# A change to a kernel

A Trainium2 kernel in raw Bass. Each change is traced through the code before it is run; then its result is given, and at the end why.

## The inputs

From the reference program:

~~~python
kernel_name = 'mk_hybrid_d1_jaxref_r8_c911b9'
~~~

The reference program's inputs, by name, type and shape:

~~~text
L0_attn_a_x: float32 [4, 512, 256]
L0_attn_a_norm_w: float32 [256]
L0_attn_a_in_proj_w: float32 [512, 256]
L0_attn_a_conv_w: float32 [4, 256, 256]
L0_attn_a_conv_b: float32 [256]
L0_attn_a_x_proj_w: float32 [96, 256]
L0_attn_a_dt_proj_w: float32 [256, 64]
L0_attn_a_dt_proj_b: float32 [256]
L0_attn_a_A_log: float32 [256, 16]
L0_attn_a_D: float32 [256]
L0_attn_a_out_proj_w: float32 [256, 256]
L0_attn_b_W_in: float32 [256, 1312]
L0_attn_b_A_log: float32 [64]
L0_attn_b_dt_bias: float32 [64]
L0_attn_b_B_norm_bias: float32 [1, 64]
L0_attn_b_C_norm_bias: float32 [1, 64]
L0_attn_b_W_out: float32 [512, 256]
L0_ffn_router_w: float32 [256, 8]
L0_ffn_router_b: float32 [8]
L0_ffn_expert_w: float32 [8, 256, 256]
L0_ffn_expert_b: float32 [8, 256]
L0_ffn_proj_w: float32 [256, 256]
L0_ffn_proj_b: float32 [256]
L0_ffn_norm_w: float32 [256]
~~~

## The kernel

This version passes the check below. Parts that the changes do not touch are left out, as marked.

~~~python
from contextlib import ExitStack
import concourse.bass as bass
import numpy as np
from concourse import mybir
F32 = mybir.dt.float32
BF16 = mybir.dt.bfloat16
F16 = mybir.dt.float16
ALU = mybir.AluOpType
ACT = mybir.ActivationFunctionType
AX = mybir.AxisListType.X
P = 128
NB = 4
T = 512
D = 256
KD = D // P
TB = T // P
NT = NB * TB
LN_EPS = 1e-5
class Chain:
    def __init__(self, eng, sem, per):
        self.eng, self.sem, self.per, self.base, self.k = eng, sem, per, 0, 0
# ... lines 22 to 37 left out
def phase_mamba(nc, x_res, ident, w, x_dram, load_later, bias, split):
    NS, R = 16, 64
# ... lines 40 to 42 left out
    with ExitStack() as ctx:
        def sb(name, shape, dt=F32):
            return ctx.enter_context(nc.sbuf_tensor("m_" + name, shape, dt))
        def ps(name, shape):
            return ctx.enter_context(nc.psum_tensor("m_" + name, shape, F32))
        def sem(name):
            return ctx.enter_context(nc.semaphore("m_" + name))
# ... lines 50 to 76 left out
        rest = sb("rest", [2 * 2 * NS, T])
# ... lines 78 to 93 left out
        front = [ps(f"front{j}", [P, T]) for j in range(2)]
        yps = ps("yps", [P, KD, T])
# ... lines 96 to 124 left out
        s_sz = sem("sz_ready")
# ... lines 126 to 141 left out
        s_g = sem("g_ready")
# ... lines 143 to 147 left out
        def is_first(b):
            return isinstance(b, int) and b == 0
# ... lines 150 to 152 left out
        def _(sp):
# ... lines 154 to 158 left out
            def rows(dst, src, sem):
# ... lines 160 to 177 left out
        def _(pool):
# ... lines 179 to 200 left out
            def residual(b, rows):
                pool.wait_ge(s_xn, b + 1)
                pool.wait_ge(s_h, b + 1)
                nc.gpsimd.tensor_tensor(rows, rows, xn[:], ALU.add).then_inc(s_res, 1)
# ... lines 205 to 223 left out
        def _(pe):
            def transposes(b):
                pe.wait_ge(s_h, b + 1)
                for k in range(KD):
                    if is_first(b):
                        pass
                    elif is_second(b):
                        pe.wait_ge(s_spin, b)
                        pe.wait_ge(s_sz, KD * b)
# ... lines 233 to 238 left out
            def in_proj(b, m, use, col, read, count):
                pe.wait_ge(s_hT, KD * (b + 1))
                pe.wait_ge(read, count)
# ... lines 242 to 267 left out
            def dt_proj(b):
                pe.wait_ge(s_dlow, b + 1)
                pe.wait_ge(s_sz, KD * b + 1)
# ... lines 271 to 305 left out
            def out_proj(b, fronts):
                pe.wait_ge(s_g, b + 1)
                pe.wait_ge(s_spin, fronts)
                pe.wait_ge(s_sz, KD * fronts)
# ... lines 310 to 356 left out
        def _(act):
# ... lines 358 to 364 left out
            def take_xc(b, k):
                act.wait_ge(s_full, full(b, XC + k))
                nc.scalar.activation(xc[:, k, CT - 1:], front[(XC + k) % 2][:], ACT.Copy).then_inc(s_xc, 1)
            def take_z(b, k):
                act.wait_ge(s_full, full(b, Z[k]))
                nc.scalar.activation(sz[:, b % 2, k, :], front[Z[k] % 2][:], ACT.Silu).then_inc(s_sz, 1)
# ... lines 371 to 376 left out
            def take_dlow(b):
                act.wait_ge(s_full, full(b, DBC))
                nc.scalar.activation(dlow[:], front[DBC % 2][0:R, :], ACT.Copy).then_inc(s_dlow, 1)
            def softplus(b):
                act.wait_ge(s_spin, b + 1)
                nc.scalar.activation(sp_e[:], sp_in[:], ACT.Exp).then_inc(s_spe, 1)
# ... lines 383 to 409 left out
            nc.scalar.activation(a_exp[:], a_log[:], ACT.Exp).then_inc(s_ae, 1)
# ... lines 411 to 416 left out
        def _(dve):
# ... lines 418 to 478 left out
            def gate(b):
# ... lines 480 to 485 left out
                dve.wait_ge(s_sz, KD * (b + 1))
                nc.vector.tensor_tensor(g, y2[:], sz[:, b % 2], ALU.mult).then_inc(s_g, 1)
            def add_output(b):
                dve.wait_ge(s_res, b + 1)
                for j in range(KD):
                    dve.wait_ge(s_o, KD * b + j + 1)
                    rows = x_res[:, bass.ds(TB * b + 2 * j, 2), :]
                    nc.vector.tensor_tensor(rows, rows, front[1 - j][:].rearrange("p (t d) -> p t d", t=2),
                                            ALU.add).then_inc(s_xo, 1)
# ... lines 495 to 543 left out
class FfnBiases:
    def __init__(self, nc, ctx, w):
# ... lines 546 to 550 left out
        self.loaded = ctx.enter_context(nc.semaphore("biases_loaded"))
# ... lines 552 to 585 left out
class FfnWeights:
    def __init__(self, nc, ctx, w, signals, kept, turn):
        E, EB = w["router_w"].shape[1], signals.EB
        self.w, self.signals, self.kept, self.turn = w, signals, kept, turn
        def sb(name, shape, dt=F32):
            return ctx.enter_context(nc.sbuf_tensor(f"f{turn}_{name}", shape, dt))
# ... lines 592 to 603 left out
class ExpertSplit:
    def __init__(self, nc, ctx, weights, scale, bias):
# ... lines 606 to 608 left out
        def sb(name, shape):
            return ctx.enter_context(nc.sbuf_tensor("split_" + name, shape, F32))
        def sem(name):
            return ctx.enter_context(nc.semaphore("split_" + name))
# ... lines 613 to 653 left out
        self.bank = bank
    def take_total(self, dve, bank):
        dve.wait_ge(self.s_sum, 1)
        self.nc.vector.tensor_reduce(self.total[:], bank[:, 0:self.NB_], AX, ALU.add).then_inc(self.s_step, 1)
# ... lines 658 to 686 left out
def phase_ffn(nc, x_res, ident, bias, weights, scale, load_now, tag):
# ... lines 688 to 694 left out
    with ExitStack() as ctx:
        def sb(name, shape, dt=F32):
            return ctx.enter_context(nc.sbuf_tensor(tag + name, shape, dt))
        def ps(name, shape):
            return ctx.enter_context(nc.psum_tensor(tag + name, shape, F32))
# ... lines 700 to 703 left out
        before = sb("before", [P, E, E])
# ... lines 705 to 714 left out
        zT = sb("zT", [P, 2, KD, P])
# ... lines 716 to 746 left out
        s_zT = sem("zT_ready")
# ... lines 748 to 761 left out
        s_y = sem("y_ready")
# ... lines 763 to 765 left out
        def is_first(t):
            return isinstance(t, int) and t == 0
# ... lines 768 to 811 left out
        def _(pe):
            def turn_z(tile, q):
                pe.wait_ge(s_z, tile + 1)
                if not is_first(tile):
                    pe.wait_ge(s_zT, tile)
# ... lines 817 to 819 left out
            def router(tile, q):
                pe.wait_ge(s_zT, tile + 1)
# ... lines 822 to 845 left out
            def project(tile, q):
                pe.wait_ge(s_cT, tile + 1)
                if not is_first(tile):
                    pe.wait_ge(s_y, tile)
# ... lines 850 to 880 left out
        def _(act):
            def take_zT(tile, q):
                act.wait_ge(s_zt, tile + 1)
                nc.scalar.activation(zh[:, q], zps[:], ACT.Copy, scale=scale.Z_UP)
                nc.scalar.activation(zT[:, q], zps[:], ACT.Copy).then_inc(s_zT, 1)
# ... lines 886 to 889 left out
            def silu(tile, q, j):
# ... lines 891 to 893 left out
                nc.scalar.activation(s[:, q, EB * j:EB * (j + 1), :].rearrange("p e n -> p (e n)"),
                                     hps[:, j, :], ACT.Silu, scale=scale.back[:]).then_inc(s_s, 1)
            def take_cT(tile, q):
                act.wait_ge(s_ct, tile + 1)
                nc.scalar.activation(cT[:, q], cps[:], ACT.Copy).then_inc(s_cT, 1)
            def square(tile, q):
                act.wait_ge(s_y, tile + 1)
# ... lines 901 to 927 left out
        def _(dve):
# ... lines 929 to 970 left out
            def rest_of_z(tile, q):
                dve.wait_ge(s_zT, tile + 1)
# ... lines 973 to 992 left out
            def add_input(tile, q, t):
                dve.wait_ge(s_o, tile + 1)
                nc.vector.tensor_tensor(y[:, q, :], ops[:], z[:, t, :], ALU.add).then_inc(s_y, 1)
            def finish(tile, q):
# ... lines 997 to 1001 left out
                nc.vector.tensor_tensor(x_res[:, tile, :], x_res[:, tile, :], o[:, q, :], ALU.add)
            def group(g, last):
# ... lines 1004 to 1008 left out
                for t in range(TB):
                    tile, q = TB * g + t, t % 2
                    ahead = not (last and t == TB - 1)
# ... lines 1012 to 1014 left out
                    if t == TB - 2 and not last:
# ... lines 1016 to 1029 left out
                if last:
# ... lines 1031 to 1047 left out
class SsdWeights:
    def __init__(self, nc, ctx, w):
        self.w = w
        H, DI, NS = w["A_log"].shape[0], w["W_out"].shape[0], w["B_norm_bias"].shape[1]
        self.w_in = ctx.enter_context(nc.sbuf_tensor("s_w_in", [P, KD, w["W_in"].shape[1]], F32))
        self.w_out = ctx.enter_context(nc.sbuf_tensor("s_w_out", [P, DI // P, D], F32))
        self.row = ctx.enter_context(nc.sbuf_tensor("s_row", [P, 2 * H + 2 * NS], F32))
        self.H, self.NS = H, NS
        self.loaded = ctx.enter_context(nc.semaphore("s_weights_loaded"))
        self.n_loads = 5 + KD
    def load(self, sp):
        w, row, H, NS, loaded = self.w, self.row, self.H, self.NS, self.loaded
        for n, name in enumerate(("A_log", "dt_bias")):
            sp.dma_start(row[:, n * H:(n + 1) * H], w[name].partition_broadcast(P)).then_inc(loaded, 16)
        for n, name in enumerate(("B_norm_bias", "C_norm_bias")):
            sp.dma_start(row[:, 2 * H + n * NS:2 * H + (n + 1) * NS],
# ... lines 1064 to 1067 left out
def phase_ssd(nc, x_res, ident, weights):
    w, w_in, w_out, row = weights.w, weights.w_in, weights.w_out, weights.row
    H = w["A_log"].shape[0]
    DI = w["W_out"].shape[0]
    HP = DI // H
    NS = w["B_norm_bias"].shape[1]
    NR = NS // 2
    Q = 32
    NC = P // Q
    NQ = P // Q
    HG = H // NQ
    NG = DI // P
    ST = NG
    REST = 2 * NS + 2 * H + NR
    BC, DT, LAM, TH = 0, 2 * NS, 2 * NS + H, 2 * NS + 2 * H
# ... lines 1083 to 1085 left out
    with ExitStack() as ctx:
        def sb(name, shape, dt=F32):
            return ctx.enter_context(nc.sbuf_tensor("s_" + name, shape, dt))
        def ps(name, shape):
            return ctx.enter_context(nc.psum_tensor("s_" + name, shape, F32))
        def sem(name):
            return ctx.enter_context(nc.semaphore("s_" + name))
        a_exp = sb("a_exp", [P, H])
        a_neg = sb("a_neg", [P, H])
        nbias = row[:, 2 * H:]
# ... lines 1096 to 1102 left out
        tri_c = sb("tri_c", [P, NC, Q])
        after = sb("after", [P, NC, Q])
        shift = sb("shift", [P, P])
        carry = sb("carry", [P, P])
        rep = sb("rep", [H, DI])
        in_chunk = sb("in_chunk", [P, NC])
        mask_rs = sb("mask_rs", [P, Q])
        mask_st = sb("mask_st", [P, Q])
# ... lines 1111 to 1116 left out
        zT = sb("zT", [P, KD, T])
        rest = sb("rest", [P, TB, REST])
        v = sb("v", [P, TB, H])
        vm = sb("vm", [P, TB, H])
        le = sb("le", [P, TB, H])
        dt = sb("dt", [P, TB, H])
        dtm = sb("dtm", [P, TB])
        th = sb("th", [P, TB, NR])
        pp = sb("pp", [P, TB, H])
        qq = v
        dA = sb("dA", [P, TB, H])
        dA2 = sb("dA2", [P, 2, TB, H])
# ... lines 1129 to 1133 left out
        kk = sb("kk", [P, TB, NR])
        arg = sb("arg", [P, TB, NR])
        aarg = kk
        sn = sb("sn", [P, TB, NR])
        cs = th
        rt = zn[:].rearrange("p t (i r) -> p (t i r)", r=NR).rearrange("p (k t a r) -> p k t a r", k=4, t=TB, a=2)
        br = sb("br", [P, TB, 2, NS])
        cbd = sb("cbd", [P, TB])
        bT = sb("bT", [P, T])
        cT = sb("cT", [P, 2, T])
        cbm = sb("cbm", [P, 2, T])
        bm = sb("bm", [P, 2, TB, NC, NS])
        gw = sb("gw", [P, 2, TB, H])
        ww = sb("ww", [P, 2, TB, H])
        dl = sb("dl", [P, 2, TB, H])
        xg = sb("xg", [P, 2, TB, DI])
        szT = sb("szT", [P, 2, NG, T])
        ecs = sb("ecs", [P, 2, NG, T])
        mst = sb("mst", [P, 2, H, Q])
        xbd = sb("xbd", [P, 2, NC, HG, NQ, HP])
        xw = sb("xw", [P, 2, DI])
        xdl = sb("xdl", [P, 2, DI])
        e = sb("e", [P, ST, NG, P])
        st = sb("st", [P, NG, 2 * NC, NS])
        pT = sb("pT", [P, NC // 2, DI])
        y = sb("y", [P, NG, P])
        y2 = sb("y2", [P, NG, P])
        strict = y2[:, 0, :].rearrange("p (c t) -> p c t", t=Q)
        gT = sb("gT", [P, NG, P])
# ... lines 1163 to 1173 stand in the diff
        s_ae = sem("a_exp_ready")
        s_var = sem("var_ready")
        s_pool = sem("pool_step")
        s_rstd = sem("rstd_ready")
        s_v = sem("vector_front_step")
        s_zn = sem("zn_ready")
        s_f = sem("front_full")
        s_zT = sem("zT_ready")
        s_rest = sem("rest_ready")
# ... lines 1183 to 1190 left out
        s_g = sem("g_ready")
# ... lines 1192 to 1195 left out
        s_xg = sem("xg_ready")
        s_hcs = sem("head_decay_ready")
        s_sz = sem("sz_ready")
        s_ecs = sem("ecs_ready")
# ... lines 1200 to 1202 left out
        s_prep = sem("x_scaled")
# ... lines 1204 to 1208 left out
        s_rs = sem("state_step")
# ... lines 1210 to 1213 left out
        s_t1 = sem("t1_ready")
        s_y = sem("y_ready")
# ... lines 1216 to 1222 left out
        ZT, RE, XP, CUM, QS, WC, BCT, CBT, HC, EC = 0, 2, 6, 11, 12, 13, 17, 18, 19, 20
        ZP = (10, 14, 15, 16)
        NF = 24
        was_read = ([(s_zT, KD, k + 1) for k in range(KD)] + [(s_rest, TB, t + 1) for t in range(TB)] +
                    [(s_xg, TB, t + 1) for t in range(TB)] + [(s_sz, NG, 1), (s_arg, 1, 1), (s_g, 1, 1), (s_dcs, 1, 1)] +
                    [(s_sz, NG, g + 1) for g in range(1, NG)] + [(s_bT, 4, 4), (s_cbm, 1, 1), (s_hcs, 1, 1)] +
                    [(s_ecs, NG, g + 1) for g in range(NG)])
        assert len(was_read) == NF
        block = ctx.enter_context(nc.Block())
        def is_first(n):
# ... lines 1233 to 1240 stand in the diff
        def _(pool):
            done = [0]
            def step(ins):
                done[0] += 1
                ins.then_inc(s_const, 1)
# ... lines 1246 to 1250 left out
            def scales(b):
                chain.begin(b)
                pool.wait_ge(s_var, b + 1)
                chain.link(nc.gpsimd.tensor_tensor(ve[:], mv[:, :, 1], eps[:], ALU.add))
                nc.gpsimd.tensor_tensor(rstd[:], ve[:], half[:, 0:TB], ALU.pow).then_inc(s_rstd, 1)
            def bc_scales(b):
                pool.wait_ge(s_bss, b + 1)
                chain.link(nc.gpsimd.tensor_tensor(bms[:], bss[:], per_ns[:], ALU.mult))
                chain.link(nc.gpsimd.tensor_tensor(bms[:], bms[:], rms_eps[:], ALU.add))
                nc.gpsimd.tensor_tensor(brr[:], bms[:], half[:], ALU.pow).then_inc(s_brr, 1)
            def spread_b(b):
                pool.wait_ge(s_br, b + 1)
                for t in range(TB):
                    ins = nc.gpsimd.tensor_tensor(bm[:, b % 2, t], bc_mid(br[:, t, 0, :], NC),
                                                  bc_last(in_chunk[:], NS), ALU.mult)
                ins.then_inc(s_bm, 1)
            def decay_operand(b, t):
                tile = TB * b + t
                pool.wait_ge(s_qq, b + 1)
                if not (isinstance(tile, int) and tile < 2):
                    pool.wait_ge(s_d, ST * tile - ST)
                nc.gpsimd.tensor_tensor(mst[:, t % 2], bc_last(dA2[:, b % 2, t, :], Q), bc_mid(mask_rs[:], H),
# ... lines 1273 to 1302 left out
            select(tri_c[:], ALU.is_ge, 0, [[Q, NC], [1, Q]], -1)
            select(tri_c[:], ALU.is_ge, 0, [[-Q, NC], [0, Q]], 1)
            select(after[:], ALU.is_gt, 0, [[-Q, NC], [-1, Q]], 1)
            select(after[:], ALU.is_gt, Q, [[Q, NC], [0, Q]], -1)
            select(shift[:], ALU.not_equal, 1, [[1, P]], -1, 1.0)
            select(carry[:], ALU.not_equal, 1 - P, [[1, P]], P, 1.0)
            select(in_chunk[:], ALU.is_ge, 0, [[-Q, NC]], 1)
            select(in_chunk[:], ALU.is_ge, Q - 1, [[Q, NC]], -1)
# ... lines 1311 to 1318 left out
            sequence(0, True)
            with pool.Fori(1, NB - 1) as b:
                sequence(b, True)
            sequence(NB - 1, False)
# ... lines 1323 to 1335 stand in the diff
                for t in range(TB):
                    mm = nc.tensor.transpose(bank[:, t * P:(t + 1) * P], zn[:, t, k * P:(k + 1) * P], ident[:])
                mm.then_inc(s_f, 1)
            def token_proj(b, t, use, cols):
                bank = claim(b, use)
                for k in range(KD):
                    mm = nc.tensor.matmul(bank[:, 0:cols.stop - cols.start], zT[:, k, t * P:(t + 1) * P],
                                          w_in[:, k, cols], start=(k == 0), stop=(k == KD - 1))
                mm.then_inc(s_f, 1)
            def project_rest(b, t):
                if t == 0:
                    pe.wait_ge(s_zT, KD * (b + 1))
                token_proj(b, t, RE + t, slice(2 * DI, 2 * DI + REST))
            def project_x(b, t):
                token_proj(b, t, XP + t, slice(DI, 2 * DI))
            def project_z(b, g):
                bank = claim(b, ZP[g])
                for k in range(KD):
                    mm = nc.tensor.matmul(bank[:], w_in[:, k, g * P:(g + 1) * P], zT[:, k, :],
                                          start=(k == 0), stop=(k == KD - 1))
                mm.then_inc(s_f, 1)
            def sum_angles(b):
                pe.wait_ge(s_qq, b + 1)
                cum = claim(b, CUM)[:, 0:TB * NR].rearrange("p (t n) -> p t n", t=TB)
                nc.tensor.matmul(cum, tri[:], th[:], start=True, stop=False, skip_group_check=True)
                for j in range(TB - 1):
                    mm = nc.tensor.matmul(cum[:, j + 1:, :], ones[:], bc_mid(th[:, j, :], TB - 1 - j),
                                          start=False, stop=(j == TB - 2), skip_group_check=True)
                mm.then_inc(s_f, 1)
            def next_token(b):
                nxt = claim(b, QS)[:, 0:TB * H].rearrange("p (t h) -> p t h", t=TB)
# ... lines 1367 to 1369 left out
            def following_decay(b):
                nc.tensor.matmul(claim(b, WC)[:, 0:TB * H], after[:].rearrange("p c t -> p (c t)"),
                                 dA[:].rearrange("p t h -> p (t h)"), start=True, stop=True).then_inc(s_f, 1)
            def turn_bc(b):
                pe.wait_ge(s_br, b + 1)
                bank = claim(b, BCT)
                for t in range(TB):
                    mm = nc.tensor.transpose(bank[:, t * P:(t + 1) * P], br[:, t].rearrange("p a n -> p (a n)"),
                                             ident[:])
                mm.then_inc(s_f, 1)
            def c_dot_b(b):
                pe.wait_ge(s_bT, 4 * (b + 1))
                bank = claim(b, CBT)
                for t in range(TB):
                    mm = nc.tensor.matmul(bank[:, t * P:(t + 1) * P], bT[:, t * P:(t + 1) * P],
# ... lines 1385 to 1387 left out
            def running_decay(b):
                bank = claim(b, HC)
                for t in range(TB):
                    mm = nc.tensor.matmul(bank[0:H, t * P:(t + 1) * P], dA[:, t, :],
# ... lines 1392 to 1394 left out
            def spread_decay(b, g):
                if g == 0:
                    pe.wait_ge(s_hcs, b + 1)
                nc.tensor.matmul(claim(b, EC + g)[:], rep[:, g * P:(g + 1) * P], bT[0:H, :], start=True,
# ... lines 1399 to 1410 left out
            def decays(tile, t, j):
# ... lines 1412 to 1414 left out
                if not (isinstance(step, int) and step < 2):
                    pe.wait_ge(s_e, step - 1)
                for i in range(NG):
                    hg = NG * j + i
                    mm = nc.tensor.matmul(dps[:, j % 2, i, :],
                                          mst[:, t % 2, hg * NQ:(hg + 1) * NQ, :].rearrange("p h s -> p (h s)"),
                                          tri_c[:].rearrange("p c t -> p (c t)"), start=(i == 0),
# ... lines 1422 to 1443 stand in the diff
                    pe.wait_ge(s_rs, 2 * NC * (2 * tile + pair))
                for i in range(2):
                    g = 2 * pair + i
                    mm = nc.tensor.matmul(sps[:, i].rearrange("p c n -> p (c n)"), xw[:, t % 2, g * P:(g + 1) * P],
                                          bm[:, b % 2, t].rearrange("p c n -> p (c n)"), start=(i == 0),
                                          stop=(i == 1), skip_group_check=True)
# ... lines 1450 to 1462 stand in the diff
                    mm = nc.tensor.transpose(out[:, g * P:(g + 1) * P],
                                             st[:, g, slot:slot + 2, :].rearrange("p c n -> p (c n)"), ident[:])
                mm.then_inc(s_pt, 1)
            def earlier_chunks(b, tile, t):
                pe.wait_ge(s_pT, 2 * (tile + 1))
                for g in range(NG):
                    for pair in range(2):
                        at, n = t * P + pair * 2 * Q, 2 * Q
                        mm = nc.tensor.matmul(ops[:, g, pair * n:(pair + 1) * n], pT[:, pair, g * P:(g + 1) * P],
                                              cT[:, b % 2, at:at + n], start=(g == 0 and pair == 0),
                                              stop=(g == NG - 1 and pair == 1), skip_group_check=True)
                mm.then_inc(s_yo, 1)
            def tail(tile):
                pe.wait_ge(s_y2, tile + 1)
                for g in range(NG):
                    nc.tensor.matmul(mps[:, D:D + 1], y2[:, g, :], ones[:, 0:1], start=(g == 0), stop=(g == NG - 1))
                pe.wait_ge(s_gT, tile + 1)
                for g in range(NG):
                    mm = nc.tensor.matmul(mps[:, 0:D], gT[:, g, :], w_out[:, g, :], start=(g == 0),
                                          stop=(g == NG - 1))
                mm.then_inc(s_tail, 1)
            def sequence(b, ahead):
                for t in range(TB):
                    tile = TB * b + t
                    started = not (is_first(b) and t == 0)
                    for j in range(ST):
                        piece = [pieces.get((ST * t + j, i)) if ahead else None for i in range(2)]
                        if j + 1 < ST:
                            decays(tile, t, j + 1)
# ... lines 1492 to 1498 stand in the diff
                        if j == 1:
                            chunk_states(b, tile, t, 1)
                        if j >= 2:
# ... lines 1502 to 1511 stand in the diff
                        if piece[1]:
                            piece[1](b + 1)
                if not ahead:
                    earlier_tokens(tile, t, ST - 1)
# ... lines 1516 to 1525 left out
                sequence(b, True)
            sequence(NB - 1, False)
        @block.scalar
        def _(act):
# ... lines 1530 to 1541 stand in the diff
                nc.scalar.activation(vm[:], vm[:], ACT.Ln, bias=1.0).then_inc(s_vl, 1)
            def tanh(b):
                chain.begin(b)
                act.wait_ge(s_rest, TB * (b + 1))
# ... lines 1546 to 1552 stand in the diff
                chain.link(nc.scalar.activation(aarg[:], arg[:], ACT.Abs))
# ... lines 1554 to 1567 stand in the diff
                    nc.scalar.activation(cT[half_, b % 2, :].rearrange("p (c i t) -> p c i t", i=2, t=Q)[:, :, i],
                                         bank[NS:2 * NS, :].rearrange("p (c i t) -> p c i t", i=2, t=Q)[:, :, i],
# ... lines 1570 to 1579 stand in the diff
                      (5, 0): lambda b: (tanh(b), take_x(b, 0)), (5, 1): lambda b: take_x(b, 1),
                      (6, 0): exps, (6, 1): lambda b: take_x(b, 2), (7, 0): lambda b: take_x(b, 3),
                      (7, 1): lambda b: take_z(b, 0), (9, 0): chunk_decay,
                      (9, 1): lambda b: (trig(b), take_z(b, 1)),
                      (10, 0): lambda b: take_z(b, 2), (10, 1): lambda b: take_z(b, 3),
# ... lines 1585 to 1587 left out
            def decay(tile, j):
# ... lines 1589 to 1592 left out
                nc.scalar.activation(e[:, j].rearrange("p g t -> p (g t)"),
                                     dps[:, j % 2].rearrange("p g t -> p (g t)"), ACT.Exp).then_inc(s_e, 1)
            def take_prev(tile, pair):
                act.wait_ge(s_pt, 2 * tile + pair + 1)
                if pair == 0 and not is_first(tile):
                    act.wait_ge(s_yo, tile)
                src = (mps, ops[:].rearrange("p g t -> p (g t)"))[pair]
                nc.scalar.activation(pT[:, pair, :], src[:], ACT.Copy).then_inc(s_pT, 1)
            def square(tile):
                act.wait_ge(s_y, tile + 1)
# ... lines 1603 to 1622 left out
            nc.scalar.activation(a_exp[:], row[:, 0:H], ACT.Exp).then_inc(s_ae, 1)
# ... lines 1624 to 1632 left out
        def _(dve):
# ... lines 1634 to 1649 left out
            def raw(b):
                dve.wait_ge(s_rest, TB * (b + 1))
                chain.link(nc.vector.tensor_tensor(v[:], rest[:, :, DT:DT + H], bc_mid(row[:, H:2 * H], TB), ALU.add))
                nc.vector.tensor_scalar(vm[:], v[:], 30.0, None, ALU.min).then_inc(s_vm, 1)
                bc = rest[:, :, 0:2 * NS]
                chain.link(nc.vector.tensor_tensor(bsq[:].rearrange("p (t a) n -> p t (a n)", t=TB), bc, bc, ALU.mult))
                nc.vector.tensor_reduce(bss[:], bsq[:], AX, ALU.add).then_inc(s_bss, 1)
            def rates(b):
                dve.wait_ge(s_vl, b + 1)
                nc.vector.tensor_tensor(dt[:], v[:], vm[:], ALU.max)
                chain.link(nc.vector.tensor_scalar(le[:], le[:], 0.5, 0.5, ALU.mult, ALU.add))
                chain.link(nc.vector.tensor_scalar(dt[:], dt[:], 1e-4, 0.5, ALU.max, ALU.min))
                nc.vector.tensor_tensor(dA[:], dt[:], bc_mid(a_neg[:], TB), ALU.mult)
                nc.vector.tensor_reduce(dtm[:], dt[:], AX, ALU.add)
                chain.link(nc.vector.tensor_tensor(pp[:], dt[:], le[:], ALU.mult))
                nc.vector.tensor_scalar(dtm[:], dtm[:], -1.0 / H, None, ALU.mult)
                chain.link(nc.vector.tensor_copy(dA2[:, b % 2], dA[:]))
                nc.vector.tensor_tensor(th[:], rest[:, :, TH:TH + NR], bc_last(dtm[:], NR), ALU.mult)
                nc.vector.tensor_tensor(qq[:], dt[:], pp[:], ALU.subtract).then_inc(s_qq, 1)
                dve.wait_ge(s_brr, b + 1)
                chain.link(nc.vector.tensor_tensor(
                    bn, rest[:, :, 0:2 * NS].rearrange("p t (a n) -> p t a n", a=2),
                    brr[:].rearrange("p (t a) -> p t a", t=TB).unsqueeze(3).to_broadcast([P, TB, 2, NS]), ALU.mult))
                chain.link(nc.vector.tensor_tensor(
                    bn.rearrange("p t a n -> p t (a n)"), bn.rearrange("p t a n -> p t (a n)"),
# ... lines 1675 to 1681 stand in the diff
                chain.link(nc.vector.scalar_tensor_tensor(arg[:], kk[:], -TWO_PI_LO, arg[:], ALU.mult, ALU.add))
                nc.vector.tensor_scalar(arg[:], arg[:], 3.1415925, -3.1415925, ALU.min, ALU.max).then_inc(s_arg, 1)
# ... lines 1684 to 1690 stand in the diff
                cosb = cs[:].unsqueeze(2).to_broadcast([P, TB, 2, NR])
                sinb = sn[:].unsqueeze(2).to_broadcast([P, TB, 2, NR])
                nc.vector.tensor_tensor(rt[:, 0], x1, cosb, ALU.mult)
                nc.vector.tensor_tensor(rt[:, 1], x2, sinb, ALU.mult)
                nc.vector.tensor_tensor(rt[:, 2], x1, sinb, ALU.mult)
                chain.link(nc.vector.tensor_tensor(rt[:, 3], x2, cosb, ALU.mult))
                nc.vector.tensor_tensor(br[:, :, :, 0:NR], rt[:, 0], rt[:, 1], ALU.subtract)
                nc.vector.tensor_tensor(br[:, :, :, NR:], rt[:, 2], rt[:, 3], ALU.add).then_inc(s_br, 1)
                dve.wait_ge(s_br, b + 1)
                dve.wait_ge(s_dcs, b + 1)
                nc.vector.tensor_tensor(ww[:, b % 2], ww[:, b % 2], gw[:, b % 2], ALU.mult)
                chain.link(nc.vector.tensor_tensor(bsq[:, 0:TB, :], br[:, :, 0, :], br[:, :, 1, :], ALU.mult))
                chain.link(nc.vector.tensor_reduce(cbd[:], bsq[:, 0:TB, :], AX, ALU.add))
                nc.vector.tensor_tensor(dl[:, b % 2], pp[:], bc_last(cbd[:], H), ALU.mult).then_inc(s_front, 1)
            def mask_cb(b):
                dve.wait_ge(s_f, full(b, CBT))
                for c in range(NC):
                    rows = slice(c * Q, (c + 1) * Q)
# ... lines 1709 to 1715 stand in the diff
            def prepare(b, tile, t):
                if t == 0:
                    dve.wait_ge(s_front, b + 1)
                    dve.wait_ge(s_xg, TB * (b + 1))
                if not (isinstance(tile, int) and tile < 2):
                    dve.wait_ge(s_Y, ST * tile - ST)
                x = xg[:, b % 2, t, :].rearrange("p (h q) -> p h q", q=HP)
                for c in range(NC):
                    for i in range(NQ):
                        src = slice(c * Q, (c + 1) * Q)
                        nc.vector.tensor_tensor(
                            xbd[i * Q:(i + 1) * Q, t % 2, c, :, i, :],
                            x[src].rearrange("p (g i) q -> p i g q", i=NQ)[:, i],
                            heads(gw[src, b % 2, t, :].rearrange("p (g i) -> p i g", i=NQ)[:, i]), ALU.mult)
                nc.vector.tensor_tensor(xw[:, t % 2, :].rearrange("p (h q) -> p h q", q=HP), x,
                                        heads(ww[:, b % 2, t, :]), ALU.mult)
                nc.vector.tensor_tensor(xdl[:, t % 2, :].rearrange("p (h q) -> p h q", q=HP), x,
                                        heads(dl[:, b % 2, t, :]), ALU.mult).then_inc(s_prep, 1)
            def mask(b, tile, t, j):
# ... lines 1735 to 1737 left out
                nc.vector.tensor_tensor(e[:, j], e[:, j], bc_mid(cbm[:, b % 2, t * P:(t + 1) * P], NG),
                                        ALU.mult).then_inc(s_em, 1)
            def carry_states(b, tile, t, pair):
                if t == 0 and pair == 0:
# ... lines 1742 to 1745 left out
                    dve.wait_ge(s_ecs, NG * (b + 1))
                elif pair == 0:
                    dve.wait_ge(s_pt, 2 * tile)
                dve.wait_ge(s_S, 2 * tile + pair + 1)
                base = 4 * NC * tile + 2 * NC * pair
                for c in range(NC):
                    for i in range(2):
                        g, n = 2 * pair + i, 2 * c + i
                        if c > 0:
                            dve.wait_ge(s_rs, base + n - 1)
                        slot = NC * (t % 2) + c
                        at = t * P + c * Q + Q - 1
                        nc.vector.scalar_tensor_tensor(st[:, g, (slot + 1) % (2 * NC), :], st[:, g, slot, :],
                                                       ecs[:, b % 2, g, at:at + 1], sps[:, i, c, :], ALU.mult,
                                                       ALU.add).then_inc(s_rs, 1)
            def combine(b, tile, t):
                dve.wait_ge(s_yo, tile + 1)
                nc.vector.tensor_tensor(y[:], ops[:], ecs[:, b % 2, :, t * P:(t + 1) * P],
                                        ALU.mult).then_inc(s_t1, 1)
                dve.wait_ge(s_t1, tile + 1)
# ... lines 1766 to 1772 stand in the diff
            def mean_square(tile):
                dve.wait_ge(s_tail, tile + 1)
                nc.vector.tensor_scalar(ms[:], mps[:, D:D + 1], 1.0 / DI, RMS_EPS, ALU.mult, ALU.add).then_inc(s_ms, 1)
            def update(tile):
                dve.wait_ge(s_rr, tile + 1)
                nc.vector.scalar_tensor_tensor(x_res[:, tile, :], mps[:, 0:D], rr[:], x_res[:, tile, :], ALU.mult,
                                               ALU.add).then_inc(s_x, 1)
# ... lines 1780 to 1812 left out
            nc.vector.tensor_tensor(strict.rearrange("p c t -> p (c t)"), tri_c[:].rearrange("p c t -> p (c t)"),
                                    ident[:], ALU.subtract).then_inc(s_mask, 1)
            dve.wait_ge(s_mask, 1)
            nc.vector.tensor_reduce(mask_st[:], strict.rearrange("p c t -> p t c"), AX, ALU.add).then_inc(s_mask, 1)
            nc.vector.tensor_reduce(mask_rs[:], after[:].rearrange("p c t -> p t c"), AX, ALU.add).then_inc(s_mask, 1)
# ... lines 1818 to 1829 left out
def hybrid_block(nc, ins, kept, out):
    with ExitStack() as ctx:
        x_res = ctx.enter_context(nc.sbuf_tensor("x_res", [P, NT, D], F32))
        ident = ctx.enter_context(nc.sbuf_tensor("ident", [P, P], F32))
# ... lines 1834 to 1839 left out
        with ExitStack() as before_ffn2:
            ssd = SsdWeights(nc, before_ffn2, s)
            with ExitStack() as before_ssd:
# ... lines 1843 to 1846 left out
                with ExitStack() as first:
                    split = ExpertSplit(nc, first, ffn1, scale, bias)
                    phase_mamba(nc, x_res, ident, a, a["x"], load_later, bias, split)
                phase_ffn(nc, x_res, ident, bias, ffn1, scale, False, "f1_")
            phase_ssd(nc, x_res, ident, ssd)
        ffn2 = FfnWeights(nc, ctx, f, signals, kept, 2)
        phase_ffn(nc, x_res, ident, bias, ffn2, scale, True, "f2_")
# ... lines 1854 to 1860 left out
def kernel(**inputs):
# ... lines 1862 to 1867 left out
    for name, value in inputs.items():
        a = np.asarray(value)
        a = np.ascontiguousarray(a.T if name in _TURNED else a)
        arrays["in_" + name] = a
        aps[name] = nc.dram_tensor("in_" + name, a.shape, mb.dt.from_np(a.dtype), kind="ExternalInput").ap()
    out = nc.dram_tensor("out_x", (NB, T, D), F32, kind="ExternalOutput").ap()
# ... lines 1874 to 1878 left out
~~~

## The check

Each version is built for the chip and then run in the instruction-level simulator with its race detector on. The run must end, and the outputs must be finite and agree with the reference within bounds. A version can fail by a data race, a semaphore race, a deadlock, NaN or inf, wrong values, a read of memory that it has not written, or a refusal by the build. The simulator fills memory that was never written with NaN and refuses most reads of bytes that still belong to an earlier tile.

## Change 1, to the kernel above

~~~diff
--- before.py
+++ after.py
@@ -1163,11 +1163,11 @@
         ms = sb("ms", [P, 1])
         rr = sb("rr", [P, 1])
         dps = ps("dps", [P, 2, NG, P])
-        yps = ps("yps", [P, 2, NG, P])
+        yps = ps("yps", [P, NG, P])
         ops = ps("ops", [P, NG, P])
         sps = ps("sps", [P, 2, NC, NS])
         mps = ps("mps", [P, T])
-        fps = ps("fps", [P, T])
+        fps = [ps(f"fps{i}", [P, T]) for i in range(2)]
         s_half = sem("half_ready")
         s_const = sem("constants_ready")
         s_mask = sem("masks_ready")
@@ -1233,8 +1233,8 @@
             return isinstance(n, int) and n == 0
         def full(b, use):
             return b * NF + use + 1
-        def front(b, use):
-            return mps if is_first(b) and use % 2 else fps
+        def front(use):
+            return fps[use % 2]
         def heads(ap, n=HP):
             return bc_last(ap, n)
         @block.gpsimd
@@ -1323,13 +1323,12 @@
         @block.tensor
         def _(pe):
             def claim(b, use):
-                last = use - 2 if is_first(b) else use - 1
-                if last >= 0:
-                    read, per, count = was_read[last]
+                if use >= 2:
+                    read, per, count = was_read[use - 2]
                     pe.wait_ge(read, per * b + count)
                 elif not is_first(b):
                     pe.wait_ge(s_ecs, NG * b)
-                return front(b, use)
+                return front(use)
             def turn_zn(b, k):
                 pe.wait_ge(s_zn, b + 1)
                 bank = claim(b, ZT + k)
@@ -1422,22 +1421,23 @@
                                           stop=(i == NG - 1), skip_group_check=True)
                 mm.then_inc(s_d, 1)
             def own_token(tile, t):
-                pe.wait_ge(s_prep, tile + 1)
-                if not (isinstance(tile, int) and tile < 2):
-                    pe.wait_ge(s_y, tile - 1)
+                if not is_first(tile):
+                    pe.wait_ge(s_y, tile)
                 for g in range(NG):
-                    nc.tensor.matmul(yps[:, t % 2, g, :], xdl[:, t % 2, g * P:(g + 1) * P], ident[:],
+                    nc.tensor.matmul(yps[:, g, :], xdl[:, t % 2, g * P:(g + 1) * P], ident[:],
                                      start=(g == 0), stop=False, skip_group_check=True)
             def earlier_tokens(tile, t, j):
                 pe.wait_ge(s_em, ST * tile + j + 1)
                 for i in range(NG):
                     for c in range(NC):
-                        mm = nc.tensor.matmul(yps[i * Q:(i + 1) * Q, t % 2, j, c * Q:(c + 1) * Q],
+                        mm = nc.tensor.matmul(yps[i * Q:(i + 1) * Q, j, c * Q:(c + 1) * Q],
                                               xbd[:, t % 2, c, NG * j + i].rearrange("p h q -> p (h q)"),
                                               e[:, j, i, c * Q:(c + 1) * Q], start=False,
                                               stop=(j == ST - 1 and c == NC - 1), skip_group_check=True)
                 mm.then_inc(s_Y, 1)
             def chunk_states(b, tile, t, pair):
+                if pair == 0:
+                    pe.wait_ge(s_prep, tile + 1)
                 if pair == 0 and t == 0:
                     pe.wait_ge(s_bm, b + 1)
                 if pair == 1 or not is_first(tile):
@@ -1450,13 +1450,13 @@
                 mm.then_inc(s_S, 1)
             def turn_prev(tile, t, pair):
                 if pair == 0:
-                    pe.wait_ge(s_rs, 4 * NC * (tile + 1))
-                    if is_first(tile):
-                        pe.wait_ge(s_ecs, NG)
+                    pe.wait_ge(s_rs, 4 * NC * tile + 2 * NC + 2)
                     if not (isinstance(tile, int) and tile < 2):
                         pe.wait_ge(s_x, tile - 1)
-                elif not is_first(tile):
-                    pe.wait_ge(s_t1, tile)
+                else:
+                    pe.wait_ge(s_rs, 4 * NC * (tile + 1))
+                    if not is_first(tile):
+                        pe.wait_ge(s_t1, tile)
                 out = (mps, ops[:].rearrange("p g t -> p (g t)"))[pair]
                 slot = NC * (t % 2) + 2 * pair
                 for g in range(NG):
@@ -1492,7 +1492,6 @@
                         elif t + 1 < TB or ahead:
                             decays(tile + 1, (t + 1) % TB, 0)
                         if j == 0:
-                            own_token(tile, t)
                             chunk_states(b, tile, t, 0)
                             if started:
                                 earlier_chunks(b if t else b - 1, tile - 1, (t - 1) % TB)
@@ -1502,10 +1501,14 @@
                             turn_prev(tile, t, j - 2)
                         if piece[0]:
                             piece[0](b + 1)
-                        if j > 0:
-                            earlier_tokens(tile, t, j - 1)
-                        elif started:
+                        if j == 0 and started:
                             earlier_tokens(tile - 1, (t - 1) % TB, ST - 1)
+                        if j == 2:
+                            own_token(tile, t)
+                            earlier_tokens(tile, t, 0)
+                            earlier_tokens(tile, t, 1)
+                        if j == 3:
+                            earlier_tokens(tile, t, 2)
                         if j == 3 and started:
                             pe.wait_ge(s_pT, 2 * tile + 1)
                             tail(tile - 1)
@@ -1530,12 +1533,12 @@
             chain = Chain(act, s_act, 2)
             def take_zT(b, k):
                 act.wait_ge(s_f, full(b, ZT + k))
-                nc.scalar.activation(zT[:, k, :], front(b, ZT + k)[:], ACT.Copy).then_inc(s_zT, 1)
+                nc.scalar.activation(zT[:, k, :], front(ZT + k)[:], ACT.Copy).then_inc(s_zT, 1)
             def take_rest(b, t):
                 act.wait_ge(s_f, full(b, RE + t))
                 if t == 0 and not is_first(b):
                     act.wait_ge(s_trig, b)
-                nc.scalar.activation(rest[:, t, :], front(b, RE + t)[:, 0:REST], ACT.Copy).then_inc(s_rest, 1)
+                nc.scalar.activation(rest[:, t, :], front(RE + t)[:, 0:REST], ACT.Copy).then_inc(s_rest, 1)
             def exps(b):
                 act.wait_ge(s_vm, b + 1)
                 chain.link(nc.scalar.activation(vm[:], vm[:], ACT.Exp))
@@ -1546,7 +1549,7 @@
                 nc.scalar.activation(le[:], rest[:, :, LAM:LAM + H], ACT.Tanh, scale=0.5)
             def take_x(b, t):
                 act.wait_ge(s_f, full(b, XP + t))
-                nc.scalar.activation(xg[:, b % 2, t, :], front(b, XP + t)[:], ACT.Silu).then_inc(s_xg, 1)
+                nc.scalar.activation(xg[:, b % 2, t, :], front(XP + t)[:], ACT.Silu).then_inc(s_xg, 1)
             def trig(b):
                 act.wait_ge(s_arg, b + 1)
                 nc.scalar.activation(sn[:], arg[:], ACT.Sin)
@@ -1554,14 +1557,14 @@
                 nc.scalar.activation(cs[:], aarg[:], ACT.Sin, bias=half_pi[:], scale=-1.0).then_inc(s_trig, 1)
             def chunk_decay(b):
                 act.wait_ge(s_f, full(b, WC))
-                nc.scalar.activation(ww[:, b % 2].rearrange("p t h -> p (t h)"), front(b, WC)[:, 0:TB * H],
+                nc.scalar.activation(ww[:, b % 2].rearrange("p t h -> p (t h)"), front(WC)[:, 0:TB * H],
                                      ACT.Exp).then_inc(s_dcs, 1)
             def take_z(b, g):
                 act.wait_ge(s_f, full(b, ZP[g]))
-                nc.scalar.activation(szT[:, b % 2, g, :], front(b, ZP[g])[:], ACT.Silu).then_inc(s_sz, 1)
+                nc.scalar.activation(szT[:, b % 2, g, :], front(ZP[g])[:], ACT.Silu).then_inc(s_sz, 1)
             def take_bc(b):
                 act.wait_ge(s_f, full(b, BCT))
-                bank = front(b, BCT)
+                bank = front(BCT)
                 for i in range(2):
                     half_ = slice(i * NS, (i + 1) * NS)
                     nc.scalar.activation(bT[half_, :], bank[0:NS, :], ACT.Copy).then_inc(s_bT, 1)
@@ -1570,10 +1573,10 @@
                                          ACT.Copy).then_inc(s_bT, 1)
             def take_head_decay(b):
                 act.wait_ge(s_f, full(b, HC))
-                nc.scalar.activation(bT[0:H, :], front(b, HC)[0:H, :], ACT.Exp).then_inc(s_hcs, 1)
+                nc.scalar.activation(bT[0:H, :], front(HC)[0:H, :], ACT.Exp).then_inc(s_hcs, 1)
             def take_decay(b, g):
                 act.wait_ge(s_f, full(b, EC + g))
-                nc.scalar.activation(ecs[:, b % 2, g, :], front(b, EC + g)[:], ACT.Copy).then_inc(s_ecs, 1)
+                nc.scalar.activation(ecs[:, b % 2, g, :], front(EC + g)[:], ACT.Copy).then_inc(s_ecs, 1)
             pieces = {(2, 0): lambda b: take_zT(b, 0), (2, 1): lambda b: take_zT(b, 1),
                       (3, 0): lambda b: take_rest(b, 0), (3, 1): lambda b: take_rest(b, 1),
                       (4, 0): lambda b: take_rest(b, 2), (4, 1): lambda b: take_rest(b, 3),
@@ -1675,7 +1678,7 @@
                     bc_mid(nbias, TB), ALU.mult))
             def angles(b):
                 dve.wait_ge(s_f, full(b, CUM))
-                cum = front(b, CUM)[:, 0:TB * NR].rearrange("p (t n) -> p t n", t=TB)
+                cum = front(CUM)[:, 0:TB * NR].rearrange("p (t n) -> p t n", t=TB)
                 chain.link(nc.vector.tensor_scalar(kk[:], cum, float(1 / (2 * np.pi)), ROUND, ALU.mult, ALU.add))
                 chain.link(nc.vector.tensor_scalar(kk[:], kk[:], ROUND, None, ALU.subtract))
                 chain.link(nc.vector.scalar_tensor_tensor(arg[:], kk[:], -TWO_PI_HI, cum, ALU.mult, ALU.add))
@@ -1684,7 +1687,7 @@
             def seen_later(b):
                 dve.wait_ge(s_f, full(b, QS))
                 nc.vector.tensor_tensor(gw[:, b % 2], pp[:],
-                                        front(b, QS)[:, 0:TB * H].rearrange("p (t h) -> p t h", t=TB), ALU.add).then_inc(s_g, 1)
+                                        front(QS)[:, 0:TB * H].rearrange("p (t h) -> p t h", t=TB), ALU.add).then_inc(s_g, 1)
             def rotate(b):
                 dve.wait_ge(s_trig, b + 1)
                 x1, x2 = bn[:, :, :, 0:NR], bn[:, :, :, NR:]
@@ -1709,7 +1712,7 @@
                     for i in range(NQ):
                         ins = nc.vector.tensor_tensor(
                             cbm[i * Q:(i + 1) * Q, b % 2, :].rearrange("p (k t) -> p k t", t=P)[:, :, rows],
-                            front(b, CBT)[rows, :].rearrange("p (k t) -> p k t", t=P)[:, :, rows],
+                            front(CBT)[rows, :].rearrange("p (k t) -> p k t", t=P)[:, :, rows],
                             bc_mid(mask_st[rows], TB), ALU.mult)
                 ins.then_inc(s_cbm, 1)
                 chain.end()
@@ -1766,7 +1769,7 @@
                 dve.wait_ge(s_Y, ST * (tile + 1))
                 if not is_first(tile):
                     dve.wait_ge(s_tail, tile)
-                nc.vector.tensor_tensor(y[:], yps[:, t % 2], y[:], ALU.add).then_inc(s_y, 1)
+                nc.vector.tensor_tensor(y[:], yps[:], y[:], ALU.add).then_inc(s_y, 1)
                 dve.wait_ge(s_y, tile + 1)
                 dve.wait_ge(s_sz, NG * (b + 1))
                 nc.vector.tensor_tensor(gT[:], y[:], szT[:, b % 2, :, t * P:(t + 1) * P], ALU.mult).then_inc(s_gT, 1)
~~~

### Trace

1. The diff, hunk by hunk.
- PSUM: `yps` goes from [P, 2, NG, P] to [P, NG, P]; `fps` becomes two [P, T] tensors.
- `front(use)` returns `fps[use % 2]`; `mps` leaves the front path.
- `claim` waits on `was_read[use - 2]` for every b, and on `s_ecs` for uses 0 and 1 when b > 0.
- `own_token` drops `s_prep` and waits `s_y >= tile`; `earlier_tokens` loses its `t % 2` index.
- `chunk_states` pair 0 gains the `s_prep` wait.
- `turn_prev` pair 0 waits a smaller `s_rs`; pair 1 waits the full count; the `s_ecs` wait on tile 0 is gone.
- `sequence` moves `own_token` and `earlier_tokens` 0 and 1 to j = 2.
- ACT and DVE readers call `front(use)`; `combine` reads `yps[:]`.

2. PSUM space. `take_x` copies a [P, 512] bank into `xg[..., DI]`, so DI = 512 and NG = 4. `turn_prev` transposes two NS-wide slots into 128 columns' worth of partitions, so NS = 64; NC = 4. Bytes per partition: `dps` 4096, `yps` 2048, `ops` 2048, `sps` 2·4·64·4 = 2048, `mps` 2048, two `fps` 4096. The total is 16384, which is 8 banks, as before. It fits exactly, and every tensor covers whole banks.

3. Is a front bank overwritten while it is read? Uses run 0 to 23, and `full(b, use)` = 24b + use + 1 counts `s_f` in that order. Use 2 waits `s_zT >= 2b + 1`, the reader of use 0. Use 13 (bank 1) waits `was_read[11]`, `s_arg >= b + 1`, raised after the last read of `cum`. Use 19 waits `was_read[17]`, `s_bT >= 4b + 4`, raised by all four copies of `take_bc`. Use 20 waits `s_cbm`, use 23 waits `s_hcs`, hence bank 1's use 21 needs its own check.

4. Step 3's last sentence has an index slip. Use 21 waits `was_read[19]`, which is `s_hcs`; use 22 waits `was_read[20]`, `s_ecs` first group; use 23 waits `was_read[21]`, second group. Each is the previous user of the same bank. For b > 0, uses 0 and 1 wait `s_ecs >= 4b`, covering uses 22 and 23 of the previous sequence. No bank is taken early, and two engines never share a front bank, since each use has one reader.

5. Did the dropped `use - 1` wait also order SBUF data? `project_rest` t = 0 waits `s_zT` itself. `sum_angles` waits `s_qq`, after which `dA`, `qq` and `th` exist for the later decay products. `turn_bc` waits `s_br`, `c_dot_b` waits `s_bT`, `spread_decay` waits `s_hcs`. Overwrites: `take_head_decay` rewrites `bT[0:H]` after `full(b, HC)`, which follows `c_dot_b` in PE order, and the Trainium skill states that matmuls complete in program order. `trig` rewrites `th` as `cs` after `s_arg`, which follows `full(b, CUM)`. `szT` of the same parity is rewritten at step 7, after PE's `tail` at t = 0, j = 3 waited `s_gT`. All remain ordered.

6. Does `own_token` read `xdl` before it is prepared? At j = 0 the PE runs `chunk_states(b, tile, t, 0)` with `pe.wait_ge(s_prep, tile + 1)`; `own_token` runs at j = 2 of the same tile on the same queue. `xbd` is read still later. `prepare(tile)` overwrites the parity after `s_Y >= 4·tile - 4`, that is all of tile - 2, whose own-token matmuls were issued before its last `earlier_tokens`. Ordered.

7. Single `yps` bank. Tile 0: no wait, group opens at j = 2 with `start` on g = 0, then pieces 0 and 1; piece 2 at j = 3; piece 3 at j = 0 of tile 1. `combine(0)` waits `s_Y >= 4` and raises `s_y` to 1 when it has read the bank. Tile 1's `own_token` waits `s_y >= 1`. Tile 15 waits 15; its piece 3 is issued by `if not ahead`. Between `start` and piece 3 nothing else opens a group there, so the cleared bits set by `own_token` stay valid for accumulation, as the PSUM page of the Trainium skill requires.

8. Can that new wait close a cycle? `s_y >= tile` needs `combine(tile - 1)`: `s_yo >= tile` from `earlier_chunks` at j = 0, `s_Y >= 4·tile` from the piece issued at j = 0, and `s_tail >= tile - 1` from `tail(tile - 2)` at j = 3 of the previous tile. All precede `own_token` on the PE. The DVE order around `combine` is left out. Previously `turn_prev` pair 1 at j = 3 already waited `s_t1 >= tile`, so only PE work between j = 2 and that point could newly matter: `own_token`, pieces 0 and 1, a second front piece and `decays(tile + 1, 0)`. Nothing printed makes `combine(tile - 1)` need one of them. `decays(tile, 3)` is issued at the top of j = 2, so masks up to 3 can be served. `decay` for the next tile reuses `e[:, 0]` after piece 0, which is behind the wait but not in front of `combine`.

9. Is `s_rs >= 16·tile + 10` enough for pair 0? It reads slots `slot` and `slot + 1` for g = 0..3. `carry_states` pair 0 raises 8 (g = 0, 1); pair 1 raises counts 9 and 10 at c = 0 for g = 2 and 3, writing `slot + 1`. For t > 0 the start slot came from c = 3 of the previous tile. At tile 0 the value is 10, at tile 5 it is 90, at tile 15 it is 250. DVE then writes slots +2 to +4, other bytes. The next tile's carry waits `s_pt >= 2·tile` before touching the read slots (its t = 0 lines are partly left out and unchanged). Pair 1 waits for all 16.

10. `mps` in pair 0. `update(tile - 2)` is covered by `s_x >= tile - 1`; `take_prev(tile - 1, 0)` by `earlier_chunks` at j = 0 waiting `s_pT >= 2·tile`. `tail(tile - 1)` writes after `s_pT >= 2·tile + 1`. The removed `s_ecs` wait guarded `mps` as a front bank, which it no longer is.

11. Weighing. The riskiest new access is tile n's accumulation into the one `yps` bank; `pe.wait_ge(s_y, tile)` closes it. The remaining doubt is the unprinted DVE order in step 8. The forecast is a pass.

Verdict before the run: it passes the check (chance of passing: 88 in 100).

### Result

The version passed the check.

## Why change 1 passed

A near version failed with a data race:

~~~text
RaceCondition: Single-core race (core 0)
READ(s_xw) without proper synchronization with prior op WRITE(s_xw) which is DVE instruction #871, but this READ is only synchronized with DVE instructions through #854.
Prior Instruction I-7821 : DVE TensorTensor out=[dt.float32@s_xw_set:[[1024, 128], [1, 512]]] in=[dt.float32@s_xg_set:[[4096, 128], [1, 512]], dt.float32@s_ww_set:[[512, 128], [1, 64], [0, 8]]] op=AluOpType.mult 
[cut]
~~~

From that version to this one:

~~~diff
--- before.py
+++ after.py
@@ -1422,5 +1422,4 @@
                 mm.then_inc(s_d, 1)
             def own_token(tile, t):
-                pe.wait_ge(s_prep, tile + 1)
                 if not is_first(tile):
                     pe.wait_ge(s_y, tile)
@@ -1438,4 +1437,6 @@
                 mm.then_inc(s_Y, 1)
             def chunk_states(b, tile, t, pair):
+                if pair == 0:
+                    pe.wait_ge(s_prep, tile + 1)
                 if pair == 0 and t == 0:
                     pe.wait_ge(s_bm, b + 1)
~~~

The easiest break was the moved wait. In the earlier kernel `own_token` ran at j = 0 ahead of `chunk_states(b, tile, t, 0)`, and its `pe.wait_ge(s_prep, tile + 1)` ordered every later PE read of `xbd`, `xw` and `xdl`. Change 1 moves `own_token` to j = 2, while `chunk_states` still reads `xw[:, t % 2, ...]` at j = 0 and j = 1.

The near version kept the wait in `own_token`. Its message reports a read of `s_xw` synchronised with DVE only through #854, while the write is DVE instruction #871, a `mult` of `s_xg` and `s_ww`: the `xw` product in `prepare`. The reading instruction is cut off. `chunk_states` is the only printed reader of `xw`, and its pair 0 call is likely the one reported.

This version waits `s_prep` under `if pair == 0:`. `s_prep` is raised by `prepare`'s last instruction, after the `xw` product, and the PE order carries the wait to pair 1, `own_token` and `earlier_tokens`.

The deciding rule is that engines are ordered only through semaphores (skill page); which wait comes first on the PE comes from the code. The single `yps` bank is kept by `pe.wait_ge(s_y, tile)`; dropping that is not run.

On a chip. No chip run of this version is shown, and a pass in the simulator leaves that open.

The trace in hindsight. The forecast was right. Step 6 decided it: it quoted the `s_prep` wait in `chunk_states`, but asked only about `xdl` and `xbd`; the operand most exposed, `xw`, read at j = 0, went unnamed.

Step 1, "moves `own_token` and `earlier_tokens` 0 and 1 to j = 2", is partly false: the removed `earlier_tokens(tile, t, j - 1)` already issued piece 1 at j = 2, so only `own_token` (from j = 0) and piece 0 (from j = 1) moved. Step 3, "use 23 waits `s_hcs`", is false: it waits `was_read[21]`, the second `s_ecs` group, as step 4 corrects. Step 4, "two engines never share a front bank", is false: `fps[1]` serves DVE at use 11 and ACT at use 13, in turns ordered by `claim`.

Recounted and holding: 16384 bytes, the `s_rs` values 10, 90 and 250, and `s_Y >= 4·tile - 4`.

Step 8 rested on the left-out DVE order; the pass settles that no cycle forms in the simulated run. Step 9 noted partly left-out carry lines; its `s_pt >= 2·tile` holds only with the next tile's own number, and counted from the tile whose slots are read the wait is `2·(tile + 1)`.

To carry over. When a block holding a semaphore wait is moved later on an engine's queue, list every buffer that wait covered and check that each earlier reader on that queue, here `chunk_states` reading `xw`, still has a wait in front of it.
